# A change to a kernel

A Trainium2 kernel in raw Bass. Each change is traced through the code before it is run; then its result is given, and at the end why.

## The inputs

The reference program's inputs, by name, type and shape:

~~~text
x: float32 [3327, 256]
adj: float32 [3327, 3327]
L0_gnn_W: float32 [256, 256]
L0_gnn_b: float32 [256]
L0_ffn_gate_w: float32 [256, 8]
L0_ffn_gate_b: float32 [8]
L0_ffn_w1: float32 [8, 256, 1024]
L0_ffn_b1: float32 [8, 1024]
L0_ffn_w2: float32 [8, 1024, 256]
L0_ffn_b2: float32 [8, 256]
L1_gnn_W: float32 [256, 256]
L1_gnn_b: float32 [256]
L1_ffn_ln1_g: float32 [256]
L1_ffn_ln1_b: float32 [256]
L1_ffn_ln2_g: float32 [256]
L1_ffn_ln2_b: float32 [256]
L1_ffn_wq: float32 [256, 256]
L1_ffn_bq: float32 [256]
L1_ffn_wk: float32 [256, 256]
L1_ffn_bk: float32 [256]
L1_ffn_wv: float32 [256, 256]
L1_ffn_bv: float32 [256]
L1_ffn_wo: float32 [256, 256]
L1_ffn_bo: float32 [256]
L1_ffn_router_w: float32 [256, 8]
L1_ffn_router_b: float32 [8]
L1_ffn_w1: float32 [8, 256, 1024]
L1_ffn_b1: float32 [8, 1024]
L1_ffn_w2: float32 [8, 1024, 256]
L1_ffn_b2: float32 [8, 256]
~~~

## The kernel

This version passes the check below. Parts that the changes do not touch are left out, as marked.

~~~python
import numpy as np
from contextlib import ExitStack
import concourse.bass as bass
from concourse import mybir
F32 = mybir.dt.float32
F32R = mybir.dt.float32r
BF16 = mybir.dt.bfloat16
I32 = mybir.dt.int32
ALU = mybir.AluOpType
ACT = mybir.ActivationFunctionType
AX = mybir.AxisListType
ds = bass.ds
TOKENS, D, HID, EXPERTS, HEADS = 3327, 256, 1024, 8, 8
P = 128
DK = D // HEADS
NT = -(-TOKENS // P)
NP = NT * P
KT = D // P
HT = HID // P
LAST = TOKENS - (NT - 1) * P
CHUNK = 256
NCH = NP // CHUNK
HALF = NT // 2
TOP_K = 2
CAPACITY = int(np.ceil(TOKENS * 1.6 / EXPERTS))
HG = HEADS // 4
ZERO_COLS = 1024
LN_EPS, GNN_EPS = 1e-5, 1e-8
N_ROWS, N_COLS = 6, 8
def slot_chunks(assigned):
    most = (assigned + EXPERTS * (CHUNK - 1)) // CHUNK
    return most + most % 2
MOE0_CHUNKS = slot_chunks(TOP_K * TOKENS)
MOE1_CHUNKS = slot_chunks(TOKENS)
NAMES = []
def named(name):
    NAMES.append(name)
    return f"{name}_{len(NAMES)}"
class Count:
    def __init__(self, sem):
        self.sem, self.value = sem, 0
    def inc(self, ins):
        ins.then_inc(self.sem, 1)
        self.value += 1
    def settle(self, eng):
        eng.wait_ge(self.sem, self.value)
ROW_RING = 4
def constants(nc, m, t, s):
# ... lines 49 to 53 left out
    with nc.sbuf_tensor(named("adj_rows"), [P, ROW_RING, NP], F32) as adj_rows, \
            nc.sbuf_tensor(named("iota_i"), [P, 64], I32) as iota_i, \
# ... lines 56 to 81 left out
        def _(act):
            for h in range(2):
                act.dma_start(m.x[:, h * HALF:(h + 1) * HALF, :], t["x"][:, h * HALF:(h + 1) * HALF, :]).then_inc(x_loaded[h], 16)
            for dst, src in ((m.wg0, t["W0"]), (m.wg1, t["W1"]), (m.gate, t["gate"]), (m.router, t["router"]),
                             (m.rows, t["rows"]), (m.cols, t["cols"]), (m.bias8, t["bias8"])):
                act.dma_start(dst[:], src).then_inc(loaded, 16)
            act.wait_ge(stats, STATS_MADE)
            act.activation(r.rs[:], r.vr[:], ACT.Sqrt).then_inc(rooted, 1)
            act.wait_ge(loaded, 16 * 7)
        @block.sync
        def _(sp):
            for i in range(NT):
                if i >= ROW_RING:
                    sp.wait_ge(rows_summed, i - ROW_RING + 1)
                sp.dma_start(adj_rows[:, i % ROW_RING, :], t["adj"][i * P:(i + 1) * P, :]).then_inc(rows_loaded[i % ROW_RING], 16)
        @block.vector
        def _(dve):
            def degrees(tiles):
                for i in tiles:
                    dve.wait_ge(rows_loaded[i % ROW_RING], i // ROW_RING * 16 + 16)
                    dve.tensor_reduce(m.deg[:, i:i + 1], adj_rows[:, i % ROW_RING, :], AX.X, ALU.add).then_inc(rows_summed, 1)
# ... lines 103 to 116 left out
STATS_MADE = 2 * NT + 1
class RowStats:
    def __init__(self, nc):
        self.nc, self.stack = nc, ExitStack()
    def __enter__(self):
        def sb(name, shape):
            return self.stack.enter_context(self.nc.sbuf_tensor(named("bn_" + name), shape, F32))
        self.st, self.mv = sb("st", [P, NT, 6]), sb("mv", [P, NT, 2])
        self.rs, self.vr, self.tmp = sb("rs", [P, NT]), sb("vr", [P, NT]), sb("tmp", [P, NT])
        return self
    def __exit__(self, *exc):
        self.stack.close()
def row_moments(dve, c, m, r):
    c.settle(dve)
    for k in range(NT):
        c.inc(dve.bn_aggr(r.mv[:, k, :], r.st[:, k, :]))
    c.settle(dve)
    c.inc(dve.tensor_scalar(r.vr[:], r.mv[:, :, 1], LN_EPS, None, ALU.add))
    dve.tensor_copy(m.mean[:], r.mv[:, :, 0])
# ... lines 136 to 139 left out
        def _(dve):
            c = Count(stats)
            for k in range(NT):
                c.inc(dve.bn_stats(r.st[:, k, :], m.x[:, k, :]))
            row_moments(dve, c, m, r)
            inverse_root(dve, c, rooted, 1, r.rs[:], r.vr[:], r.tmp[:])
            c.inc(dve.tensor_copy(m.rs[:], r.rs[:]))
            c.settle(dve)
        @block.scalar
        def _(act):
            act.wait_ge(stats, STATS_MADE)
            act.activation(r.rs[:], r.vr[:], ACT.Sqrt).then_inc(rooted, 1)
def inverse_root(dve, c, rooted, n, r, w, tmp):
    dve.wait_ge(rooted, n)
    for ins in (lambda: dve.reciprocal(r, r),
                lambda: dve.tensor_tensor(tmp, r, r, ALU.mult),
                lambda: dve.tensor_tensor(tmp, tmp, w, ALU.mult),
                lambda: dve.tensor_scalar(tmp, tmp, -0.5, 1.5, ALU.mult, ALU.add),
                lambda: dve.tensor_tensor(r, r, tmp, ALU.mult)):
        c.inc(ins())
        c.settle(dve)
def inverse_roots(nc, m, s):
    guard, rooted = s("guarded"), s("rooted")
    with nc.sbuf_tensor(named("deg_tmp"), [P, 4, NT], F32) as tmp, nc.Block() as block:
        @block.vector
        def _(dve):
            c = Count(guard)
            c.inc(dve.tensor_scalar(tmp[:, 0, :], m.deg[:], GNN_EPS, None, ALU.add))
            c.inc(dve.tensor_scalar(tmp[:, 1, :], m.deg[:], 1e-34, None, ALU.max))
            c.inc(dve.tensor_scalar(tmp[:, 2, :], m.deg[:], 0.0, None, ALU.is_gt))
            inverse_root(dve, c, rooted, 1, m.dis0[:], tmp[:, 0, :], tmp[:, 3, :])
            inverse_root(dve, c, rooted, 2, m.dis1[:], tmp[:, 1, :], tmp[:, 3, :])
            c.inc(dve.tensor_tensor(m.dis1[:], m.dis1[:], tmp[:, 2, :], ALU.mult))
            c.settle(dve)
        @block.scalar
        def _(act):
            act.wait_ge(guard, 2)
            act.activation(m.dis0[:], tmp[:, 0, :], ACT.Sqrt).then_inc(rooted, 1)
            act.activation(m.dis1[:], tmp[:, 1, :], ACT.Sqrt).then_inc(rooted, 1)
def normalise(nc, m, s, src, dst, keep=None):
    stats, rooted, applied, kept = s("stats"), s("var_rooted"), s("applied"), s("src_kept")
    DVE_SHARE = NT * 3 // 5
    with nc.sbuf_tensor(named("bn_st"), [P, NT, 6], F32) as st, nc.sbuf_tensor(named("bn_mv"), [P, NT, 2], F32) as mv, \
            nc.sbuf_tensor(named("bn_rs"), [P, NT], F32) as rs, nc.sbuf_tensor(named("bn_nb"), [P, NT], F32) as nb, \
            nc.sbuf_tensor(named("bn_vr"), [P, NT], F32) as vr, \
# ... lines 185 to 203 left out
        def _(act):
            act.wait_ge(stats, 2 * NT + 1)
            act.activation(rs[:], vr[:], ACT.Sqrt).then_inc(rooted, 1)
            act.wait_ge(applied, 1)
            if keep is not None:
                act.wait_ge(kept, 16)
            for k in range(DVE_SHARE, NT):
                act.activation(dst[:, k, :], src[:, k, :], ACT.Identity, bias=nb[:, k:k + 1], scale=rs[:, k:k + 1])
            act.drain()
        if keep is not None:
            @block.sync
            def _(sp):
                sp.dma_start(keep, src[:].rearrange("p t d -> p (t d)")).then_inc(kept, 16)
                sp.wait_ge(kept, 16)
def transposed_products(nc, m, s, src, products, take_act, take_dve, n_psum, affine=None, tail_sp=None, on_pool=None):
    turned, copied, multiplied = s("turned"), s("copied"), s("multiplied")
    act_took, dve_took = s("act_took"), s("dve_took")
    with nc.sbuf_tensor(named("xt"), [P, 2, KT, P], F32) as xt, nc.psum_tensor(named("ps_turn"), [P, 2, 512], F32) as ps_turn, \
            nc.psum_tensor(named("ps_prod"), [P, 2, n_psum, 512], F32) as ps, nc.Block() as block:
        @block.tensor
        def _(pe):
            def turn(k):
                if k >= 2:
                    pe.wait_ge(copied, k - 1)
                for j in range(KT):
                    last = pe.transpose(ps_turn[:, k % 2, j * P:(j + 1) * P], src[:, k, j * P:(j + 1) * P], m.ident[:])
                last.then_inc(turned, 1)
            def multiply(k):
                pe.wait_ge(copied, k + 1)
                if k >= 2:
                    pe.wait_ge(act_took, k - 1)
                    pe.wait_ge(dve_took, k - 1)
                products(pe, xt[:, k % 2], ps[:, k % 2]).then_inc(multiplied, 1)
# ... lines 237 to 242 left out
        def _(act):
            def copy(k):
                act.wait_ge(turned, k + 1)
                if k >= 2:
                    act.wait_ge(multiplied, k - 1)
                for j in range(KT):
                    if affine:
                        last = act.activation(xt[:, k % 2, j, :], ps_turn[:, k % 2, j * P:(j + 1) * P], ACT.Identity,
                                              bias=affine[1][:, j:j + 1], scale=affine[0][:, j:j + 1])
                if not affine:
                    last = act.activation(xt[:, k % 2].rearrange("p j n -> p (j n)"), ps_turn[:, k % 2, 0:D], ACT.Copy)
                last.then_inc(copied, 1)
# ... lines 255 to 262 left out
        def _(dve):
            for k in range(NT):
                dve.wait_ge(multiplied, k + 1)
                take_dve(dve, k, ps[:, k % 2], act_took, dve_took)
            dve.wait_ge(dve_took, NT)
        if tail_sp:
            @block.sync
            def _(sp):
                tail_sp(sp, act_took, dve_took)
        if on_pool:
            @block.gpsimd
            def _(pool):
                on_pool(pool)
RCHUNK = 512
PIECE = 2
PIECES = NT // PIECE
PIECE_RING = 4
RAW_RING = 6
def graph_layer(nc, m, t, s, w, dis, bias, relu, slots, chunks):
    widths = [min(RCHUNK, NP - c * RCHUNK) for c in range(-(-NP // RCHUNK))]
    jobs = [(c, pc) for c in range(len(widths)) for pc in range(PIECES)]
    first_row_tile = [c * RCHUNK // P for c in range(len(widths) + 1)]
    first_row_tile[-1] = NT
    PRODUCTS_AT, TAKE_AT = 3, 8
# ... lines 287 to 292 left out
    with ExitStack() as ctx:
        def sb(name, shape, dt=F32):
            return ctx.enter_context(nc.sbuf_tensor(named(name), shape, dt))
# ... lines 296 to 302 left out
        acc = ctx.enter_context(nc.psum_tensor(named("ps_acc"), [P, 2, KT, RCHUNK], F32))
        ps = ctx.enter_context(nc.psum_tensor(named("ps_gnn"), [P, RCHUNK // P, 512], F32))
        block = ctx.enter_context(nc.Block())
        @block.gpsimd
        def _(pool):
            pool.memset(zeros[:], 0.0).then_inc(zero_made, 1)
            pool.wait_ge(zero_made, 1)
            cols = chunks * CHUNK // P * D
            view = slots[0:chunks * CHUNK, :].rearrange("(p n) d -> p (n d)", p=P)
            starts = range(0, cols, ZERO_COLS)
            for n in starts:
                width = min(ZERO_COLS, cols - n)
                pool.dma_start(view[:, n:n + width], zeros[:, 0:width]).then_inc(cleared, 16)
            pool.wait_ge(cleared, 16 * len(starts))
        @block.sync
        def _(sp):
            for g, (c, pc) in enumerate(jobs):
                if g >= RAW_RING:
                    sp.wait_ge(lo_made, g - RAW_RING + 1)
                n = PIECE * widths[c]
                src = t["adjT"][c * PIECES + pc] if widths[c] == RCHUNK else t["adjT_tail"][pc]
                sp.dma_start(raw[:, g % RAW_RING, 0:n], src).then_inc(loaded[g % RAW_RING], 16)
        @block.scalar
        def _(act):
            def evacuate(c):
                n = widths[c]
                act.wait_ge(used, (c + 1) * PIECES)
                if c >= 2:
                    act.wait_ge(multiplied, first_row_tile[c - 1])
                act.activation(sums[:, c % 2, :, 0:n], acc[:, c % 2, :, 0:n], ACT.Copy).then_inc(evacuated, 1)
            for g, (c, pc) in enumerate(jobs):
# ... lines 334 to 341 left out
                act.activation(hi[:, g % PIECE_RING, 0:n], raw[:, g % RAW_RING, 0:n], ACT.Copy).then_inc(hi_made, 1)
                if c and pc == PIECE_RING - 1:
                    evacuate(c - 1)
            evacuate(len(widths) - 1)
        @block.tensor
        def _(pe):
            def rows_times_w(c):
                pe.wait_ge(evacuated, c + 1)
                for i in range(widths[c] // P):
                    if c:
                        pe.wait_ge(taken, first_row_tile[c - 1] + i + 1)
                    for j in range(KT):
                        last = pe.matmul(ps[:, i, 0:D], sums[:, c % 2, j, i * P:(i + 1) * P], w[:, j, :],
                                         start=j == 0, stop=j == KT - 1)
                    last.then_inc(multiplied, 1)
            for g, (c, pc) in enumerate(jobs):
                n = widths[c]
                if c == 0:
                    pe.wait_ge(y_lo_made, PIECE * (pc + 1))
                elif pc == 0 and c >= 2:
                    pe.wait_ge(evacuated, c - 1)
                pe.wait_ge(hi_made, g + 1)
                pe.wait_ge(lo_made, g + 1)
                for a in range(PIECE):
                    k = PIECE * pc + a
                    at = slice(a * n, (a + 1) * n)
                    for j in range(KT):
                        cols = slice(j * P, (j + 1) * P)
                        out = acc[:, c % 2, j, 0:n]
                        pe.matmul(out, y_hi[:, k, cols], hi[:, g % PIECE_RING, at], start=k == 0, stop=False)
                        pe.matmul(out, y_hi[:, k, cols], lo[:, g % PIECE_RING, at], start=False, stop=False)
                        last = pe.matmul(out, y_lo[:, k, cols], hi[:, g % PIECE_RING, at], start=False, stop=k == NT - 1)
                last.then_inc(used, 1)
                if c and pc == PRODUCTS_AT:
                    rows_times_w(c - 1)
            rows_times_w(len(widths) - 1)
        @block.vector
        def _(dve):
            def scale_row_tile(k):
                if k >= 2 * PIECE:
                    dve.wait_ge(y_lo_made, k - 2 * PIECE + 1)
                dve.tensor_scalar(y[:, k % (2 * PIECE), :], m.x[:, k, :], m.mean[:, k:k + 1], factor[:, k:k + 1],
                                  ALU.subtract, ALU.mult).then_inc(t_made, 1)
            def split_row_tile(k):
                dve.wait_ge(y_hi_made, k + 1)
                dve.tensor_tensor(y_lo[:, k, :], y[:, k % (2 * PIECE), :], y_hi[:, k, :].bitcast(F32),
                                  ALU.subtract).then_inc(y_lo_made, 1)
            def take(c):
                for i in range(widths[c] // P):
                    k = first_row_tile[c] + i
                    dve.wait_ge(multiplied, k + 1)
                    if k >= 2:
                        dve.wait_ge(chain, k - 1)
                    dve.scalar_tensor_tensor(tmp[:, k % 2, :], ps[:, i, 0:D], dis[:, k:k + 1], bias,
                                             ALU.mult, ALU.add).then_inc(taken, 1)
                    dve.wait_ge(taken, k + 1)
                    if relu:
                        dve.scalar_tensor_tensor(m.x[:, k, :], tmp[:, k % 2, :], 0.0, m.x[:, k, :], ALU.max, ALU.add).then_inc(chain, 1)
                    else:
                        dve.tensor_tensor(m.x[:, k, :], tmp[:, k % 2, :], m.x[:, k, :], ALU.add).then_inc(chain, 1)
            dve.tensor_tensor(factor[:], m.rs[:], dis[:], ALU.mult).then_inc(scaled, 1)
# ... lines 403 to 405 left out
            for g, (c, pc) in enumerate(jobs):
# ... lines 407 to 413 left out
                dve.tensor_tensor(lo[:, g % PIECE_RING, 0:n], raw[:, g % RAW_RING, 0:n],
                                  hi[:, g % PIECE_RING, 0:n].bitcast(F32), ALU.subtract).then_inc(lo_made, 1)
                if c and pc == TAKE_AT:
                    take(c - 1)
            take(len(widths) - 1)
            dve.wait_ge(chain, NT)
def mixture_routes(nc, m, s, bias, top, capacity, chunks, slot_sets, weights, idle_pool=None):
    c_act, c_dve, c_pe = s("route_exp"), s("route_dve"), s("route_sums")
    with ExitStack() as ctx:
        def sb(name, shape, dt=F32):
            return ctx.enter_context(nc.sbuf_tensor(named("rt_" + name), shape, dt))
# ... lines 425 to 433 left out
        ps = ctx.enter_context(nc.psum_tensor(named("ps_rank"), [P, 2, 512], F32))
        block = ctx.enter_context(nc.Block())
        W = NT * EXPERTS
        rounds = 1 if capacity is None else 2
        def over_experts(a):
            return a.rearrange("p (t a) -> p t a", a=1).broadcast_to([P, NT, EXPERTS])
        def by_expert(a):
            return a.rearrange("p (a e) -> p a e", a=1).broadcast_to([P, NT, EXPERTS])
        @block.vector
        def _(dve):
            c = Count(c_dve)
            def do(ins):
                c.inc(ins)
                c.settle(dve)
            up = m.iota[:, 1:EXPERTS + 1]
            do(dve.tensor_tensor(mask[:], m.logits[:], by_expert(bias), ALU.add))
            do(dve.tensor_reduce(best[:], mask[:], AX.X, ALU.max))
            do(dve.tensor_tensor(key[:], mask[:], over_experts(best[:]), ALU.subtract))
            dve.wait_ge(c_act, 1)
# ... lines 453 to 455 left out
            def first_of(values, hot):
                do(dve.tensor_reduce(best[:], values[:], AX.X, ALU.max))
                do(dve.tensor_tensor(key[:], values[:], over_experts(best[:]), ALU.is_equal))
                do(dve.tensor_tensor(key[:], key[:], by_expert(m.falling[:]), ALU.mult))
                do(dve.tensor_reduce(total[:], key[:], AX.X, ALU.max))
                do(dve.tensor_tensor(hot[:], key[:], over_experts(total[:]), ALU.is_equal))
            do(dve.tensor_scalar(m.falling[:], m.iota[:, 0:EXPERTS], -1.0, float(EXPERTS), ALU.mult, ALU.add))
# ... lines 463 to 468 left out
            def ranks():
                mask_at.append(c.value)
                dve.wait_ge(c_pe, len(mask_at))
                do(dve.memset(carry[:, 0, :], 0.0))
                for k in range(NT):
                    do(dve.tensor_tensor(carry[:, k + 1, :], carry[:, k, :],
                                         ps[:, 1, k * EXPERTS:(k + 1) * EXPERTS], ALU.add))
                do(dve.tensor_tensor(rank[:], carry[:, 0:NT, :],
                                     ps[:, 0, 0:W].rearrange("p (t e) -> p t e", e=EXPERTS), ALU.add))
            do(dve.tensor_tensor(mask[:], hots[0][:], hots[1][:], ALU.add))
            do(dve.tensor_tensor(mask[:], mask[:], over_experts(m.real[:]), ALU.mult))
            ranks()
            if capacity is not None:
                do(dve.scalar_tensor_tensor(key[:], rank[:], float(capacity), mask[:], ALU.is_lt, ALU.mult))
                do(dve.tensor_tensor(key[:], key[:], by_expert(up), ALU.mult))
                do(dve.tensor_reduce(best[:], key[:], AX.X, ALU.max))
                do(dve.tensor_scalar(weights[0][:], best[:], 0.0, None, ALU.is_gt))
                do(dve.tensor_tensor(mask[:], key[:], over_experts(best[:]), ALU.is_equal))
                do(dve.tensor_tensor(mask[:], mask[:], over_experts(weights[0][:]), ALU.mult))
                ranks()
                rows_of, ok = [mask], weights[0]
            else:
                rows_of, ok = hots, m.real
            do(dve.tensor_tensor(steps[:], carry[:, NT, :].rearrange("p (e a) -> p e a", a=1).broadcast_to([P, EXPERTS, NCH]),
# ... lines 493 to 514 left out
            def _(pool):
                idle_pool()
        @block.scalar
        def _(act):
            act.wait_ge(c_dve, 3)
            act.activation(prob[:], key[:], ACT.Exp).then_inc(c_act, 1)
        @block.tensor
        def _(pe):
            for r in range(rounds):
                pe.wait_ge(c_dve, mask_at[r])
                flat = mask[:].rearrange("p t e -> p (t e)")
                pe.matmul(ps[:, 0, 0:W], m.before[:], flat, start=True, stop=True)
                pe.matmul(ps[:, 1, 0:W], m.ones[:], flat, start=True, stop=True).then_inc(c_pe, 1)
def mixture_scatter(nc, m, s, rows, slots, puts):
    sent = s("rows_sent")
    with nc.Block() as block:
        @block.gpsimd
        def _(pool):
            for put in puts:
                for k in range(NT):
                    pool.indirect_dma_start(out=slots, out_offset=bass.IndirectOffsetOnAxis(put[:, k:k + 1], 0),
                                            in_=rows[:, k, :], in_offset=None).then_inc(sent, 16)
            pool.wait_ge(sent, 16 * NT * len(puts))
def expert_layers(nc, m, t, s, layer, chunks, slots, results):
    loaded = [s("expert_loaded0"), s("expert_loaded1")]
# ... lines 540 to 546 left out
    TT = CHUNK // P
    W = KT * HID
    PAIRS = HT // 2
    with ExitStack() as ctx:
        def sb(name, shape, dt=F32):
            return ctx.enter_context(nc.sbuf_tensor(named("ex_" + name), shape, dt))
# ... lines 553 to 558 left out
        ps_t = ctx.enter_context(nc.psum_tensor(named("ps_ex_t"), [P, KT, 512], F32))
        ps_h = ctx.enter_context(nc.psum_tensor(named("ps_ex_h"), [P, 4, 512], F32))
        ps_o = ctx.enter_context(nc.psum_tensor(named("ps_ex_o"), [P, TT, 512], F32))
        block = ctx.enter_context(nc.Block())
        def each_chunk(eng, one):
            with eng.Fori(0, chunks // 2 - 1) as i:
                one(i * 2, 0, True)
                one(i * 2 + 1, 1, True)
            one(chunks - 2, 0, True)
            one(chunks - 1, 1, False)
        @block.sync
        def _(sp):
            with sp.Fori(0, chunks // 2) as i:
                for k in range(2):
                    n = i * 2 + k
                    sp.wait_ge(weights_lo, n * 2 + 2)
                    e = sp.value_load(m.owner[0:1, ds(n, 1)], min_val=0, max_val=EXPERTS - 1)
                    sp.dma_start(rows[:, k], slots[ds(i * 2 * CHUNK + k * CHUNK, CHUNK), :].rearrange("(a p) d -> p a d", p=P)).then_inc(loaded[k], 16)
                    for dst, src in ((w[:, k, 0, :], w1_d), (w[:, k, 1, :], w2_d)):
                        sp.dma_start(dst, src[ds(e, 1)].rearrange("a p n -> (a p) n")).then_inc(loaded[k], 16)
                    sp.wait_ge(out_made, n + 1)
                    for dst, src in ((b1[:, k, :], b1_d), (b2[:, k, :], b2_d)):
                        sp.dma_start(dst, src[ds(e, 1)].rearrange("a p n -> (a p) n")).then_inc(bias_loaded[k], 16)
        def arrived(eng, n, k):
            eng.wait_ge(loaded[k], n * 24 + (48 - 24 * k))
        @block.tensor
        def _(pe):
            def turn(n, k):
                arrived(pe, n, k)
                for a in range(TT):
                    for j in range(KT):
                        last = pe.transpose(ps_t[:, j, a * P:(a + 1) * P], rows[:, k, a, j * P:(j + 1) * P], m.ident[:])
                last.then_inc(turned, 1)
            def three(out, hi, lo, by_hi, by_lo, start, stop):
                pe.matmul(out, hi, by_hi, start=start, stop=False)
                pe.matmul(out, hi, by_lo, start=False, stop=False)
                return pe.matmul(out, lo, by_hi, start=False, stop=stop)
            turn(0, 0)
            def one(n, k, has_next):
# ... lines 598 to 621 left out
            def prepare(n, k):
                act.wait_ge(turned, n + 1)
                act.activation(rt_hi[:], ps_t[:, :, 0:CHUNK], ACT.Copy).then_inc(rows_hi, 1)
                arrived(act, n, k)
                for layer in range(2):
                    act.activation(w_hi[:, k, layer, :], w[:, k, layer, :], ACT.Copy).then_inc(weights_hi, 1)
            prepare(0, 0)
            def one(n, k, has_next):
                act.wait_ge(bias_loaded[k], n * 16 + (32 - 16 * k))
                for h in range(HT):
                    act.wait_ge(hidden_ps, n * HT + (h + 1))
                    if h % 2 == 0:
                        act.wait_ge(hidden_lo, n * PAIRS + (h // 2 + 1))
                    act.activation(hid[:, h, :], ps_h[:, h % 4, 0:CHUNK], ACT.Gelu, bias=b1[:, k, h:h + 1]).then_inc(gelu_made, 1)
                if has_next:
                    prepare(n + 1, 1 - k)
# ... lines 638 to 644 left out
            def prepare(n, k):
                dve.wait_ge(rows_hi, n + 1)
                dve.tensor_tensor(rt_lo[:], ps_t[:, :, 0:CHUNK], rt_hi[:].bitcast(F32), ALU.subtract).then_inc(rows_lo, 1)
                for layer in range(2):
                    dve.wait_ge(weights_hi, n * 2 + (layer + 1))
                    dve.tensor_tensor(w_lo[:, k, layer, :], w[:, k, layer, :], w_hi[:, k, layer, :].bitcast(F32),
                                      ALU.subtract).then_inc(weights_lo, 1)
# ... lines 652 to 670 left out
        def _(pool):
            pool.sem_inc(res_free, 2)
            with pool.Fori(0, chunks // 2) as i:
                for k in range(2):
                    n = i * 2 + k
                    pool.wait_ge(out_made, n + 3)
                    pool.dma_start(results[ds(i * 2 * CHUNK + k * CHUNK, CHUNK), :].rearrange("(a p) d -> p a d", p=P),
                                   res[:, k]).then_inc(stored[k], 16)
                    pool.wait_ge(stored[k], i * 16 + 16)
                    pool.sem_inc(res_free, 1)
def mixture_gather(nc, m, s, results, gets, weights, x):
    RING = 4
    come = [s(f"row_come{k}") for k in range(RING)]
    added = s("row_added")
    with nc.sbuf_tensor(named("got"), [P, RING, D], F32) as got, nc.Block() as block:
        jobs = [(k, c) for k in range(NT) for c in range(len(gets))]
        @block.gpsimd
        def _(pool):
            for n, (k, c) in enumerate(jobs):
                if n >= RING:
                    pool.wait_ge(added, n - RING + 1)
                pool.indirect_dma_start(out=got[:, n % RING, :], out_offset=None, in_=results,
                                        in_offset=bass.IndirectOffsetOnAxis(gets[c][:, k:k + 1], 0)).then_inc(come[n % RING], 16)
        @block.vector
        def _(dve):
            for n, (k, c) in enumerate(jobs):
                dve.wait_ge(come[n % RING], 16 * (n // RING) + 16)
                if n:
                    dve.wait_ge(added, n)
                dve.scalar_tensor_tensor(x[:, k, :], got[:, n % RING, :], weights[c][:, k:k + 1], x[:, k, :],
                                         ALU.mult, ALU.add).then_inc(added, 1)
            dve.wait_ge(added, len(jobs))
def gate_logits(nc, m, s, src, w):
    def products(pe, xt, ps):
        for j in range(KT):
            last = pe.matmul(ps[:, 0, 0:EXPERTS], xt[:, j, :], w[:, j, :], start=j == 0, stop=j == KT - 1)
        return last
    def take_act(act, k, ps, took):
        act.activation(m.logits[:, k, :], ps[:, 0, 0:EXPERTS], ACT.Copy).then_inc(took, 1)
    def take_dve(dve, k, ps, act_took, took):
        dve.sem_inc(took, 1)
    transposed_products(nc, m, s, src, products, take_act, take_dve, 1)
def mixture(nc, m, t, s, layer, src, gate, bias, capacity, chunks, slots, results, x, idle_pool=None):
    n_rows = TOP_K if capacity is None else 1
    with ExitStack() as ctx:
        def sb(name, shape, dt=F32):
            return ctx.enter_context(nc.sbuf_tensor(f"mx{layer}_" + name, shape, dt))
        slot_sets = [(sb(f"put{c}", [P, NT], I32), sb(f"get{c}", [P, NT], I32)) for c in range(n_rows)]
        weights = [sb(f"weight{c}", [P, NT]) for c in range(n_rows)]
        gate_logits(nc, m, s, src, gate)
        mixture_routes(nc, m, s, bias, TOP_K, capacity, chunks, slot_sets, weights, idle_pool)
        mixture_scatter(nc, m, s, src, slots, [put for put, _ in slot_sets])
        expert_layers(nc, m, t, s, layer, chunks, slots, results)
        mixture_gather(nc, m, s, results, [get for _, get in slot_sets], weights, x)
def project(nc, m, t, s):
    loaded, kept, bias_added = s("qkv_loaded"), [s("qk_kept0"), s("qk_kept1")], s("bias_added")
    G = 2 * HG
    with nc.sbuf_tensor(named("wqk"), [P, 2, KT, D], F32) as wqk, nc.sbuf_tensor(named("wv"), [P, KT, D], F32) as wv, \
            nc.sbuf_tensor(named("qk_hi"), [P, 2, G, P], F32R) as hi, nc.sbuf_tensor(named("qk_lo"), [P, 2, G, P], F32R) as lo:
        with nc.Block() as block:
            @block.sync
            def _(sp):
                sp.dma_start(wqk[:, 0], t["wq"]).then_inc(loaded, 16)
                sp.dma_start(wqk[:, 1], t["wk"]).then_inc(loaded, 16)
                sp.dma_start(wv[:], t["wv"]).then_inc(loaded, 16)
                sp.wait_ge(loaded, 48)
        def products(pe, xt, ps):
            for g in range(G):
                for j in range(KT):
                    pe.matmul(ps[:, 0, g * P:(g + 1) * P], wqk[:, g // HG, j, g % HG * P:(g % HG + 1) * P], xt[:, j, :],
                              start=j == 0, stop=j == KT - 1)
            for j in range(KT):
                last = pe.matmul(ps[:, 1, 0:D], xt[:, j, :], wv[:, j, :], start=j == 0, stop=j == KT - 1)
            return last
        def take_act(act, k, ps, took):
            if k >= 2:
                act.wait_ge(kept[k % 2], k // 2 * 32)
            for g in range(G):
                last = act.activation(hi[:, k % 2, g, :], ps[:, 0, g * P:(g + 1) * P], ACT.Identity,
                                      bias=m.cols[:, 4 + g:5 + g])
            last.then_inc(took, 1)
        def take_dve(dve, k, ps, act_took, took):
            dve.tensor_tensor(m.xhat[:, k, :], ps[:, 1, 0:D], m.rows[:, 4, :], ALU.add)
            dve.wait_ge(act_took, k + 1)
            for g in range(G):
                last = dve.scalar_tensor_tensor(lo[:, k % 2, g, :], ps[:, 0, g * P:(g + 1) * P], m.cols[:, 4 + g:5 + g],
                                                hi[:, k % 2, g, :].bitcast(F32), ALU.add, ALU.subtract)
            last.then_inc(took, 1)
        def store(sp, act_took, dve_took):
            for k in range(NT):
                sp.wait_ge(act_took, k + 1)
                sp.wait_ge(dve_took, k + 1)
                for n, part in enumerate((hi, lo)):
                    sp.dma_start(m.qk[n, :, :, k * P:(k + 1) * P].rearrange("g p n -> p g n"),
                                 part[:, k % 2].bitcast(F32)).then_inc(kept[k % 2], 16)
            for k in range(2):
                sp.wait_ge(kept[k], 16 * NT)
        def add_output_bias(pool):
            pool.tensor_tensor(m.x[:], m.x[:], m.rows[:, 5:6, :].broadcast_to([P, NT, D]), ALU.add).then_inc(bias_added, 1)
            pool.wait_ge(bias_added, 1)
        transposed_products(nc, m, s, m.xhat, products, take_act, take_dve, 2,
                            affine=(m.cols[:, 0:2], m.cols[:, 2:4]), tail_sp=store, on_pool=add_output_bias)
KEYS = 512
STACK = 3 * DK
FOUR = 4
QT = CHUNK // P
RING = 6
POOL_TILES = [i * 23 // 13 for i in range(14)]
POOL_ADDS = len(POOL_TILES) - 1
CYCLES = NT // 2
BLOCKS = HG * NCH
MAX_AHEAD, ROW_AT, DIVIDE_AT, OUT_AT = 19, 9, 1, 4
K_PIECES = [(0, 7), (7, 14), (14, 20), (20, NT)]
def attention_jobs():
    jobs = {}
    count = 0
    full = [("max", qt, hp, kc) for kc in range(NP // KEYS) for qt in range(QT) for hp in range(2)]
    full += [("tail", 0, hp, NP // KEYS) for hp in range(2)]
    for cycle in range(-MAX_AHEAD, BLOCKS * CYCLES + OUT_AT + 1):
        now = []
        ahead, j = divmod(cycle + MAX_AHEAD, CYCLES)
        if ahead < BLOCKS:
            now += [(kind, ahead, qt, hp, kc) for kind, qt, hp, kc in full[2 * j:2 * j + 2]]
        g, c = divmod(cycle, CYCLES)
        if c == ROW_AT and 0 <= g + 1 < BLOCKS:
            now.append(("row", g + 1, 0, 0, 0))
        if c == OUT_AT and g >= 1:
            now.append(("out", g - 1, 0, 0, 0))
        jobs[cycle] = [(count + n,) + job for n, job in enumerate(now)]
        count += len(now)
    return jobs
def attend(nc, m, t, s):
    jobs = attention_jobs()
    flat = [job for cycle in sorted(jobs) for job in jobs[cycle]]
    last_max = {job[2]: job[0] for job in flat if job[1] == "tail"}
    freed_by_act = [sum(job[1] == "row" for job in flat[:n + 1]) for n in range(len(flat))]
    UNITS = 2 * NT
    S_BANKS = 3
    scale = float(DK) ** -0.5
    k_loaded = [s(f"k_loaded{p}") for p in range(len(K_PIECES))]
    keys_loaded, queries_loaded = [s("keys_loaded0"), s("keys_loaded1")], [s("queries_loaded0"), s("queries_loaded1")]
    q_loaded, wo_loaded = [s("q_loaded0"), s("q_loaded1")], s("wo_loaded")
    ones_row = s("ones_row")
    scored, exped, used = s("scored"), s("exped"), s("probs_used")
    x_made, x_free, max_made, rows_made = s("x_made"), s("x_free"), s("max_made"), s("rows_made")
    pool_added, summed, evacuated, context = s("pool_added"), s("summed"), s("evacuated"), s("context")
    with ExitStack() as ctx:
        def sb(name, shape, dt=F32):
            return ctx.enter_context(nc.sbuf_tensor(named("at_" + name), shape, dt))
        def pb(name, shape):
            return ctx.enter_context(nc.psum_tensor("ps_" + name, shape, F32))
        kst, qst = sb("kst", [STACK + 1, FOUR, NP], F32R), sb("qst", [STACK + 1, 2, FOUR, CHUNK], F32R)
        keys, queries = sb("keys", [P, HG, NP], F32R), sb("queries", [P, 2, CHUNK], F32R)
        probs, wo = sb("probs", [P, RING, FOUR, CHUNK]), sb("wo", [P, HG, D])
        pool_sum = sb("pool_sum", [P, 2, FOUR, CHUNK])
        part_max, maxima = sb("part_max", [P, 2, FOUR, QT, NP // KEYS + 1]), sb("maxima", [P, FOUR * QT], BF16)
        oz, rden, cx = sb("oz", [P, 2, CHUNK]), sb("rden", [P, CHUNK]), sb("cx", [P, CHUNK])
        ps_s, ps_oz = pb("s", [P, S_BANKS, 2, CHUNK]), pb("oz", [P, 2, CHUNK])
        ps_x = pb("x", [P, 4, KEYS])
        block = ctx.enter_context(nc.Block())
        @block.sync
        def _(sp):
            def load_stack(hg, piece):
                cols = slice(K_PIECES[piece][0] * P, K_PIECES[piece][1] * P)
                for r, part in enumerate((0, 0, 1)):
                    sp.dma_start(kst[r * DK:(r + 1) * DK, :, cols].bitcast(F32),
                                 m.qk[part, HG + hg, :, cols].rearrange("(h p) n -> p h n", p=DK)).then_inc(k_loaded[piece], 16)
            def load_keys(hg):
                sp.dma_start(keys[:, hg, :].bitcast(F32), m.qk[0, HG + hg]).then_inc(keys_loaded[hg], 16)
            def load_queries(g):
                hg, b = divmod(g, NCH)
                if g >= 2:
                    sp.wait_ge(x_made, last_max[g - 2] + 1)
                sp.dma_start(queries[:, g % 2, :].bitcast(F32), m.qk[0, hg, :, b * CHUNK:(b + 1) * CHUNK]).then_inc(queries_loaded[g % 2], 16)
            def load_query_stack(g):
                hg, b = divmod(g, NCH)
                if g >= 2:
                    sp.wait_ge(scored, (g - 1) * UNITS)
                for r, part in enumerate((0, 1, 0)):
                    sp.dma_start(qst[r * DK:(r + 1) * DK, g % 2, :, :].bitcast(F32),
                                 m.qk[part, hg, :, b * CHUNK:(b + 1) * CHUNK].rearrange("(h p) n -> p h n", p=DK)).then_inc(q_loaded[g % 2], 16)
# ... lines 852 to 854 left out
            load_query_stack(0)
            for piece in range(len(K_PIECES)):
                load_stack(0, piece)
            load_query_stack(1)
            sp.dma_start(wo[:], t["wo"]).then_inc(wo_loaded, 16)
            load_keys(1)
            load_queries(2)
            for g in range(2, BLOCKS):
                if g + 1 < BLOCKS and g != NCH + 1:
                    load_queries(g + 1)
                load_query_stack(g)
# ... lines 866 to 872 left out
        def _(pool):
            pool.memset(kst[STACK:STACK + 1].bitcast(F32), 1.0).then_inc(ones_row, 1)
            for g in range(BLOCKS):
                for n, k in enumerate(POOL_TILES[1:], 1):
                    tile = g * NT + k
                    pool.wait_ge(exped, 2 * tile + 2)
                    if n == 1:
                        if g >= 2:
                            pool.wait_ge(summed, g - 1)
                        pool.tensor_tensor(pool_sum[:, g % 2], probs[:, (g * NT + POOL_TILES[0]) % RING], probs[:, tile % RING],
                                           ALU.add).then_inc(pool_added, 1)
                    else:
                        pool.wait_ge(pool_added, g * POOL_ADDS + n - 1)
                        pool.tensor_tensor(pool_sum[:, g % 2], pool_sum[:, g % 2], probs[:, tile % RING], ALU.add).then_inc(pool_added, 1)
        @block.tensor
        def _(pe):
            def scores(g, k):
                hg = g // NCH
                for n, (start, _) in enumerate(K_PIECES):
                    if k == start and g % NCH == 0:
                        pe.wait_ge(k_loaded[n], 48 * (hg + 1))
                for j in range(2):
                    unit = (g * NT + k) * 2 + j
                    if unit >= S_BANKS:
                        pe.wait_ge(exped, unit - S_BANKS + 1)
                    for hh in range(2):
                        last = pe.matmul(ps_s[:, unit % S_BANKS, hh, :], kst[:, 2 * j + hh, k * P:(k + 1) * P],
                                         qst[:, g % 2, 2 * j + hh, :], start=True, stop=True)
                    last.then_inc(scored, 1)
            def shares(source, rows, stop):
                for h in range(FOUR):
                    last = pe.matmul(ps_oz[h * DK:(h + 1) * DK, 1, :], m.ones[0:rows, 0:DK], source[0:rows, h, :],
                                     start=False, stop=stop, skip_group_check=True)
                return last
            def values(g, k):
                hg, tile = g // NCH, g * NT + k
                rows = LAST if k == NT - 1 else P
                pe.wait_ge(exped, 2 * tile + 2)
                if k == 0 and g:
                    pe.wait_ge(evacuated, g)
                for h in range(FOUR):
                    last = pe.matmul(ps_oz[h * DK:(h + 1) * DK, 0, :], m.xhat[0:rows, k, (hg * FOUR + h) * DK:(hg * FOUR + h + 1) * DK],
                                     probs[0:rows, tile % RING, h, :], start=k == 0, stop=k == NT - 1, skip_group_check=True)
                if k not in POOL_TILES:
                    last = shares(probs[:, tile % RING], rows, False)
                last.then_inc(used, 1)
            def close(g):
                pe.wait_ge(pool_added, (g + 1) * POOL_ADDS)
                shares(pool_sum[:, g % 2], P, True).then_inc(summed, 1)
            def run(job):
                u, kind, g, qt, hp, kc = job
                pair = u % 2 * 2
                if u >= 2 and flat[u - 2][1] == "row":
                    pe.wait_ge(rows_made, freed_by_act[u - 2])
                elif u >= 2:
                    pe.wait_ge(x_free, u - 1 - freed_by_act[u - 2])
                if kind == "max":
                    if qt == hp == kc == 0:
                        pe.wait_ge(queries_loaded[g % 2], g // 2 * 16 + 16)
                        pe.wait_ge(keys_loaded[g // NCH], 16)
                    for hh in range(2):
                        at = slice((2 * hp + hh) * DK, (2 * hp + hh + 1) * DK)
                        last = pe.matmul(ps_x[:, pair + hh, :], queries[at, g % 2, qt * P:(qt + 1) * P],
                                         keys[at, g // NCH, kc * KEYS:(kc + 1) * KEYS], start=True, stop=True)
                elif kind == "tail":
                    for q in range(QT):
                        for hh in range(2):
                            at = slice((2 * hp + hh) * DK, (2 * hp + hh + 1) * DK)
                            last = pe.matmul(ps_x[:, pair + hh, q * CHUNK:q * CHUNK + NP - kc * KEYS], queries[at, g % 2, q * P:(q + 1) * P],
                                             keys[at, g // NCH, kc * KEYS:NP], start=True, stop=True)
                elif kind == "row":
                    pe.wait_ge(max_made, g + 1)
                    for h in range(FOUR):
                        for q in range(QT):
                            last = pe.matmul(ps_x[STACK:STACK + 1, pair + h // 2, h % 2 * CHUNK + q * P:h % 2 * CHUNK + (q + 1) * P],
                                             maxima[:, h * QT + q:h * QT + q + 1], m.ident_b[:], start=True, stop=True)
                else:
                    pe.wait_ge(context, 2 * (g + 1))
                    for q in range(QT):
                        last = pe.matmul(ps_x[:, pair + q, 0:D], cx[:, q * P:(q + 1) * P], wo[:, g // NCH, :], start=True, stop=True)
                last.then_inc(x_made, 1)
            pe.wait_ge(ones_row, 1)
            pe.wait_ge(wo_loaded, 16)
            for cycle in sorted(jobs):
                g, c = divmod(cycle, CYCLES)
                if 0 <= g < BLOCKS:
                    if c == 0:
                        pe.wait_ge(q_loaded[g % 2], g // 2 * 48 + 48)
# ... lines 961 to 963 left out
                for job in jobs[cycle]:
                    run(job)
                if g >= 0 and c:
                    if g < BLOCKS:
                        values(g, 2 * c - 2)
                        values(g, 2 * c - 1)
                elif g >= 1:
                    values(g - 1, NT - 2)
                    values(g - 1, NT - 1)
                    close(g - 1)
        @block.scalar
        def _(act):
            def exponentials(g, k):
                tile = g * NT + k
                if tile >= RING:
                    act.wait_ge(used, tile - RING + 1)
                    before, kb = divmod(tile - RING, NT)
                    if kb in POOL_TILES:
                        act.wait_ge(pool_added, before * POOL_ADDS + max(1, POOL_TILES.index(kb)))
                for j in range(2):
                    act.wait_ge(scored, 2 * tile + j + 1)
                    act.activation(probs[:, tile % RING, 2 * j:2 * j + 2], ps_s[:, (2 * tile + j) % S_BANKS], ACT.Exp,
                                   scale=scale).then_inc(exped, 1)
            for cycle in sorted(jobs):
                g, c = divmod(cycle, CYCLES)
                if 0 <= g < BLOCKS:
                    exponentials(g, 2 * c)
                    exponentials(g, 2 * c + 1)
                for u, kind, block_of, *_ in jobs[cycle]:
                    if kind == "row":
                        act.wait_ge(x_made, u + 1)
                        act.activation(qst[STACK:STACK + 1, block_of % 2, :, :].rearrange("p h n -> p (h n)"),
                                       ps_x[STACK:STACK + 1, u % 2 * 2:u % 2 * 2 + 2, :].rearrange("p a n -> p (a n)"),
                                       ACT.Copy, scale=-1.0).then_inc(rows_made, 1)
                if g >= 1 and c == 0:
                    act.wait_ge(summed, g)
                    if g >= 2:
                        act.wait_ge(context, 2 * (g - 1))
                    act.activation(oz[:], ps_oz[:], ACT.Copy).then_inc(evacuated, 1)
        @block.vector
        def _(dve):
            def take(job):
                u, kind, g, qt, hp, kc = job
                pair, heads = slice(u % 2 * 2, u % 2 * 2 + 2), slice(2 * hp, 2 * hp + 2)
                dve.wait_ge(x_made, u + 1)
                if kind == "max":
                    if qt == hp == kc == 0 and g >= 2:
                        dve.wait_ge(max_made, g - 1)
                    dve.tensor_reduce(part_max[:, g % 2, heads, qt, kc], ps_x[:, pair, :], AX.X, ALU.max).then_inc(x_free, 1)
                elif kind == "tail":
                    both = ps_x[:, pair, :].rearrange("p a (q n) -> p a q n", q=QT)
                    dve.tensor_reduce(part_max[:, g % 2, heads, :, kc], both[:, :, :, 0:TOKENS - kc * KEYS], AX.X, ALU.max).then_inc(x_free, 1)
                    if hp == 1:
                        dve.wait_ge(x_free, u + 1 - freed_by_act[u])
                        dve.tensor_reduce(maxima[:], part_max[:, g % 2].rearrange("p h q k -> p (h q) k"), AX.X, ALU.max).then_inc(max_made, 1)
                else:
                    b = g % NCH * QT
                    dve.tensor_tensor(m.x[:, b:b + QT, :], ps_x[:, pair, 0:D], m.x[:, b:b + QT, :], ALU.add).then_inc(x_free, 1)
            for cycle in sorted(jobs):
                g, c = divmod(cycle, CYCLES)
                for job in jobs[cycle]:
                    if job[1] != "row":
                        take(job)
                if g >= 1 and c == DIVIDE_AT:
                    dve.wait_ge(evacuated, g)
                    if g >= 2:
                        dve.wait_ge(context, 2 * g - 2)
                    dve.reciprocal(rden[:], oz[:, 1, :]).then_inc(context, 1)
                    dve.wait_ge(context, 2 * g - 1)
                    dve.tensor_tensor(cx[:], oz[:, 0, :], rden[:], ALU.mult).then_inc(context, 1)
            dve.wait_ge(x_free, len(flat) - freed_by_act[-1])
def attention(nc, m, t, s):
    normalise(nc, m, s, m.x, m.x, keep=m.x_kept)
    normalise(nc, m, s, m.x, m.xhat)
    project(nc, m, t, s)
    attend(nc, m, t, s)
def second_mixture(nc, m, t, s):
    normalise(nc, m, s, m.x, m.xhat)
    scaled, loaded, added = s("ln2_scaled"), s("x_back"), s("back_added")
    with nc.sbuf_tensor(named("x_back"), [P, NT, D], F32) as back, nc.Block() as block:
        @block.sync
        def _(sp):
            sp.dma_start(back[:].rearrange("p t d -> p (t d)"), m.x_kept).then_inc(loaded, 16)
        @block.gpsimd
        def _(pool):
            pool.wait_ge(loaded, 16)
            pool.tensor_tensor(m.x[:], m.x[:], back[:], ALU.add).then_inc(added, 1)
            pool.wait_ge(added, 1)
        @block.vector
        def _(dve):
            dve.tensor_tensor(m.xhat[:], m.xhat[:], m.rows[:, 2:3, :].broadcast_to([P, NT, D]), ALU.mult).then_inc(scaled, 1)
            dve.wait_ge(scaled, 1)
            dve.tensor_tensor(m.xhat[:], m.xhat[:], m.rows[:, 3:4, :].broadcast_to([P, NT, D]), ALU.add).then_inc(scaled, 1)
            dve.wait_ge(scaled, 2)
    mixture(nc, m, t, s, 1, m.xhat, m.router, m.bias8[:, 1, :], CAPACITY, MOE1_CHUNKS, m.slots1, m.results1, m.x)
class Memory:
    def __init__(self, nc, ctx):
        def sb(name, shape, dt=F32):
            return ctx.enter_context(nc.sbuf_tensor("k_" + name, shape, dt))
        def dram(name, shape):
            return nc.dram_tensor(name, shape, F32).ap()
        self.pool_dma = []
        self.x, self.xhat = sb("x", [P, NT, D]), sb("xhat", [P, NT, D])
        self.ident, self.ident_b = sb("ident", [P, P]), sb("ident_b", [P, P], BF16)
        self.ones, self.before = sb("ones", [P, P]), sb("before", [P, P])
        self.real, self.token, self.token_f = sb("real", [P, NT]), sb("token", [P, NT], I32), sb("token_f", [P, NT])
        self.iota, self.falling = sb("iota", [P, 64]), sb("falling", [P, EXPERTS])
# ... lines 1071 to 1082 left out
def program(nc, t, out, phases="gnn0 moe0 gnn1 att moe1"):
    NAMES.clear()
    with ExitStack() as ctx:
        used = [0]
        def stage():
            taken = []
            def sem(name):
                used[0] += 1
                taken.append(nc.alloc_semaphore(f"{name}_{used[0]}"))
                return taken[-1]
            return taken, sem
# ... lines 1094 to 1097 left out
        if "gnn0" in phases:
            graph_layer(nc, m, t, s, m.wg0, m.dis0, m.rows[:, 0, :], False, m.slots0, MOE0_CHUNKS)
        if "moe0" in phases:
            _, s = stage()
            normalise(nc, m, s, m.x, m.xhat)
            mixture(nc, m, t, s, 0, m.xhat, m.gate, m.bias8[:, 0, :], None, MOE0_CHUNKS, m.slots0, m.results0, m.x,
                    idle_pool=lambda: nc.clear_and_free_semaphores([x for x in first if x is not m.pool_dma[0]]))
        if "gnn1" in phases:
            _, s = stage()
# ... lines 1107 to 1118 left out
            def _(sp):
                sp.dma_start(out, m.x[:]).then_inc(put, 16)
                sp.wait_ge(put, 16)
# ... lines 1122 to 1133 left out
    def by_feature(w):
        return w.reshape(KT, P, -1).transpose(1, 0, 2)
# ... lines 1136 to 1150 left out
def kernel(**inputs):
    import concourse.bacc as bacc
    from concourse.bass_utils import run_bass_kernel_spmd
    nc = bacc.Bacc("TRN2", target_bir_lowering=False, num_devices=1)
    arrays = host_layout(inputs)
    t = {n: nc.dram_tensor(n, a.shape, F32, kind="ExternalInput").ap() for n, a in arrays.items()}
    out = nc.dram_tensor("out", (P, NT, D), F32, kind="ExternalOutput").ap()
    program(nc, t, out)
    r = run_bass_kernel_spmd(nc, [arrays], core_ids=[0])
    return r.results[0]["out"].transpose(1, 0, 2).reshape(NP, D)[:TOKENS]
~~~

## The check

Each version is built for the chip and then run in the instruction-level simulator with its race detector on. The run must end, and the outputs must be finite and agree with the reference within bounds. A version can fail by a data race, a semaphore race, a deadlock, NaN or inf, wrong values, a read of memory that it has not written, or a refusal by the build. The simulator fills memory that was never written with NaN and refuses most reads of bytes that still belong to an earlier tile. The race detector takes semaphore waits and drains, with what follows from them, as order. Queue order serves between TensorE's matmuls and transposes, except in the row-tile case below; on another engine it does not order a compute instruction's write after an earlier compute instruction's read, whatever the distance. It also counts as data races, when nothing orders them, two engines on one PSUM bank and 32-partition quadrant, reads included; two matmuls from different row tiles of one tiling mode into one bank and quadrant; and two Pool instructions in which different Q7 cores both read or both write the same 16 partitions, the cores being counted from each operand's start partition. A wait on an engine's compute instruction covers its earlier compute instructions. Most reads of SBUF or PSUM bytes last written under another tensor's name are refused, padding included.

## Change 1, to the kernel above

~~~diff
--- before.py
+++ after.py
@@ -777,6 +777,7 @@
 RING = 6
 POOL_TILES = [i * 23 // 13 for i in range(14)]
 POOL_ADDS = len(POOL_TILES) - 1
+DVE_TILES = [2, 6, 9, 13, 16, 20]
 CYCLES = NT // 2
 BLOCKS = HG * NCH
 MAX_AHEAD, ROW_AT, DIVIDE_AT, OUT_AT = 19, 9, 1, 4
@@ -813,6 +814,7 @@
     ones_row = s("ones_row")
     scored, exped, used = s("scored"), s("exped"), s("probs_used")
     x_made, x_free, max_made, rows_made = s("x_made"), s("x_free"), s("max_made"), s("rows_made")
+    dve_added = s("dve_added")
     pool_added, summed, evacuated, context = s("pool_added"), s("summed"), s("evacuated"), s("context")
     with ExitStack() as ctx:
         def sb(name, shape, dt=F32):
@@ -822,7 +824,7 @@
         kst, qst = sb("kst", [STACK + 1, FOUR, NP], F32R), sb("qst", [STACK + 1, 2, FOUR, CHUNK], F32R)
         keys, queries = sb("keys", [P, HG, NP], F32R), sb("queries", [P, 2, CHUNK], F32R)
         probs, wo = sb("probs", [P, RING, FOUR, CHUNK]), sb("wo", [P, HG, D])
-        pool_sum = sb("pool_sum", [P, 2, FOUR, CHUNK])
+        pool_sum, dve_sum = sb("pool_sum", [P, 2, FOUR, CHUNK]), sb("dve_sum", [P, FOUR, CHUNK])
         part_max, maxima = sb("part_max", [P, 2, FOUR, QT, NP // KEYS + 1]), sb("maxima", [P, FOUR * QT], BF16)
         oz, rden, cx = sb("oz", [P, 2, CHUNK]), sb("rden", [P, CHUNK]), sb("cx", [P, CHUNK])
         ps_s, ps_oz = pb("s", [P, S_BANKS, 2, CHUNK]), pb("oz", [P, 2, CHUNK])
@@ -913,11 +915,13 @@
                 for h in range(FOUR):
                     last = pe.matmul(ps_oz[h * DK:(h + 1) * DK, 0, :], m.xhat[0:rows, k, (hg * FOUR + h) * DK:(hg * FOUR + h + 1) * DK],
                                      probs[0:rows, tile % RING, h, :], start=k == 0, stop=k == NT - 1, skip_group_check=True)
-                if k not in POOL_TILES:
+                if k not in POOL_TILES and k not in DVE_TILES:
                     last = shares(probs[:, tile % RING], rows, False)
                 last.then_inc(used, 1)
             def close(g):
                 pe.wait_ge(pool_added, (g + 1) * POOL_ADDS)
+                pe.wait_ge(dve_added, (g + 1) * (len(DVE_TILES) - 1))
+                shares(dve_sum[:], P, False)
                 shares(pool_sum[:, g % 2], P, True).then_inc(summed, 1)
             def run(job):
                 u, kind, g, qt, hp, kc = job
@@ -980,6 +984,8 @@
                     before, kb = divmod(tile - RING, NT)
                     if kb in POOL_TILES:
                         act.wait_ge(pool_added, before * POOL_ADDS + max(1, POOL_TILES.index(kb)))
+                    if kb in DVE_TILES:
+                        act.wait_ge(dve_added, before * (len(DVE_TILES) - 1) + max(1, DVE_TILES.index(kb)))
                 for j in range(2):
                     act.wait_ge(scored, 2 * tile + j + 1)
                     act.activation(probs[:, tile % RING, 2 * j:2 * j + 2], ps_s[:, (2 * tile + j) % S_BANKS], ACT.Exp,
@@ -1019,11 +1025,27 @@
                 else:
                     b = g % NCH * QT
                     dve.tensor_tensor(m.x[:, b:b + QT, :], ps_x[:, pair, 0:D], m.x[:, b:b + QT, :], ALU.add).then_inc(x_free, 1)
+            def add(g, k):
+                n, tile = DVE_TILES.index(k), g * NT + k
+                done = g * (len(DVE_TILES) - 1) + n - 1
+                dve.wait_ge(exped, 2 * tile + 2)
+                if done:
+                    dve.wait_ge(dve_added, done)
+                if n == 1:
+                    if g:
+                        dve.wait_ge(summed, g)
+                    dve.tensor_tensor(dve_sum[:], probs[:, (g * NT + DVE_TILES[0]) % RING], probs[:, tile % RING], ALU.add).then_inc(dve_added, 1)
+                else:
+                    dve.tensor_tensor(dve_sum[:], dve_sum[:], probs[:, tile % RING], ALU.add).then_inc(dve_added, 1)
             for cycle in sorted(jobs):
                 g, c = divmod(cycle, CYCLES)
                 for job in jobs[cycle]:
                     if job[1] != "row":
                         take(job)
+                if 0 <= g < BLOCKS:
+                    for k in (2 * c - 2, 2 * c - 1):
+                        if k in DVE_TILES[1:]:
+                            add(g, k)
                 if g >= 1 and c == DIVIDE_AT:
                     dve.wait_ge(evacuated, g)
                     if g >= 2:
~~~

### Trace

1. The diff, hunk by hunk.
- `DVE_TILES = [2, 6, 9, 13, 16, 20]`: a new list of key tiles.
- `dve_added = s("dve_added")`: a new semaphore.
- `dve_sum`: a new SBUF tensor [P, 4, 256] F32, one copy, 4096 bytes per partition.
- `values`: PE drops `shares` for the DVE tiles. `close`: a wait on `dve_added`, and a new `shares(dve_sum[:], P, False)` into `ps_oz[..., 1, :]`.
- `exponentials` on ACT: a wait on `dve_added` before a `probs` slot is rewritten.
- DVE: `add(g, k)` reads `probs`, writes `dve_sum`, and is called after `take` of the same cycle.

2. Constants by hand. NT = 26, NP = 3328, CYCLES = 13, BLOCKS = 2 * 13 = 26. POOL_TILES = 0, 1, 3, 5, 7, 8, 10, 12, 14, 15, 17, 19, 21, 23. The DVE tiles 2, 6, 9, 13, 16, 20 do not meet them. PE keeps 4, 11, 18, 22, 24, 25, so every tile is counted once. Tile 25, with 127 real rows, stays on PE, so no padded row enters `dve_sum`.

3. Is there room? The printed tensors of `attend` with `m.x` and `m.xhat`: x, xhat and keys take 3 * 26624 = 79872; kst 53248; qst 8192; queries 2048; probs 24576; wo 2048; pool_sum 8192; dve_sum 4096; part_max 448; oz, rden and cx 4096; maxima a few bytes. That is about 186.8 thousand bytes. Part of `Memory` is left out, so the total cannot be formed; the growth is 4 KiB. Nothing printed points to a refusal.

4. Are the new operands legal? `dve_sum[:]` and `probs[:, slot]` are SBUF F32, both [P, 4, 256], starting at partition 0 on the Vector engine. `shares` indexes `source[0:rows, h, :]`, which fits [P, 4, 256]. The first add writes `dve_sum` from two `probs` slots, so no byte is read before it is written.

5. Which counts does `add` use? With 5 adds per block, k=6 in g=0 has n=1 and done=0, so it has no `dve_added` wait and brings the count to 1. k=9 waits 1, k=13 waits 2, k=16 waits 3, k=20 waits 4, ending at 5. In g=1, k=6 waits 5 and `summed` >= 1. `close(g)` waits 5(g+1). These counts agree, and the chain of waits orders the read after write on `dve_sum`, which DVE's in-order queue alone would not make safe.

6. Can the overwrite of `dve_sum` in block g race with PE's read in `close(g-1)`? `dve.wait_ge(summed, g)` covers it: the increment sits on the last matmul of `close(g-1)`, and MATMULs complete in program order. No race there.

7. Do the slots of `probs` hold long enough? Tile 2 is in slot 2, read by the add for k=6, and rewritten by the exponentials of tile 8. ACT there computes divmod(2, 26) = (0, 2) and waits `dve_added` >= max(1, 0) = 1. Tile 6 in slot 0 is rewritten by tile 12 with max(1, 1) = 1. Tile 9 goes to tile 15 with 2; tile 20 to tile 26 with 5. The protection is right in value. What remains is whether the waited-for adds can run early enough.

8. Where does each add stand in the DVE stream? `for k in (2 * c - 2, 2 * c - 1)` places k=6 at c=4, k=9 at c=5, k=13 at c=7, k=16 at c=9, k=20 at c=11. ACT rewrites their slots in tile 8 (c=4), tile 15 (c=7), tile 19 (c=9), tile 22 (c=11) and tile 26 (next block, c=0). The later adds:
- k=9 at c=5 is needed by ACT at c=7.
- k=13 at c=7 is needed at c=9.
- k=16 at c=9 is needed at c=11.
- k=20 at c=11 is needed at the next c=0.

Each has two cycles of slack. Only the first pair has its add at c=4 and its need at c=4.

9. What does DVE wait for before the add of k=6 in g=0? It first does `take(job)` for every job of cycle 4. There `divmod(4 + 19, 13)` = (1, 10), so ahead=1 < 26 and `full[20:22]` gives two "max" jobs (24 "max" and 2 "tail" entries make 26, two per cycle). Each `take` begins with `dve.wait_ge(x_made, u + 1)`. So the add stands behind the PE matmuls of cycle 4's jobs.

10. What does PE do in cycle 4 before those jobs? Lines 961 to 963 are left out, directly before `for job in jobs[cycle]: run(job)`. No printed line calls `scores`, and everything after `run(job)` in the loop is printed without it. The calls must therefore be in those lines, ahead of `run(job)`. ACT's cycle 4 uses tiles 8 and 9 and PE's `values` there uses tiles 6 and 7, so the fitting calls are for tiles 2c and 2c+1. The exact arguments are inferred.

11. `scores(0, 8)` and `scores(0, 9)` with S_BANKS = 3: unit 16 waits `exped` >= 14, unit 17 waits 15, unit 18 waits 16, unit 19 waits 17. Tiles 0 to 7 give 16 increments. The seventeenth is the exponential of unit 16, tile 8, j=0. So PE cannot finish `scores(0, 9)`, nor reach `run(job)` of cycle 4, until ACT has done the first half of tile 8.

12. Can ACT do that half? Tile 8 waits `used` >= 3, met by `values(0, 2)` at PE cycle 2. Then comes the new `act.wait_ge(dve_added, 1)`, placed before `for j in range(2)`, so both halves stand behind it. The value 1 comes only from the add for k=6.

13. The ring closes: ACT (tile 8) needs `dve_added` 1; DVE needs `x_made` of cycle 4's first job; PE reaches that job only after unit 19, which needs `exped` 17; that is ACT's tile 8. Could PE be ahead with `x_made`? Counts follow the job numbers u, and cycle 4's jobs are issued only in cycle 4. Could DVE pass? The `take` precedes the `add` in one stream, and its wait blocks what follows. No timing opens the ring.

14. Correction check on Pool: it waits only on `exped`, `summed` and its own count, and tile 7's add needs `exped` 16, which is available. It increments neither `dve_added` nor `x_made`, so it does not help.

15. Does anything fail earlier? Before cycle 4 no new access runs: the first `dve_sum` write is the blocked add, and no value is finished. The earlier phases are untouched. The `shares` group in `ps_oz` bank column 1 still follows `values` with `start=k == 0`, so the accumulation order is kept.

16. Weighing: races, counts and operands close; the circular wait in block 0, cycle 4, is met on every schedule. The one reservation is the unseen call lines, whose place before `run(job)` is forced by the print. The forecast is that the run stops in `attend` with ACT, PE and DVE waiting on one another.

Verdict before the run: it deadlocks (chance of passing: 4 in 100).

### Result

The version deadlocked.

~~~text
DeadlockException: Deadlock detected!
simulate(): machine quiescent with 45 timeline(s) still parked — deadlock:
  core 0 I-10139: parked on SemWait { wait: SyncWait { sync_type: semaphore, id: 188, ant_name: Some("exped_120"), wait_mode: sem_ge_imm, wait_value: Some(17), wait_reg: None }, receive_overhead_ns: 29 }
  core 0 I-20882: parked on SemWait { wait: SyncWait { sync_type: semaphore, id: 194, ant_name: Some("dve_added_126"), wait_mode: sem_ge_imm, wait_value: Some(1), wait_reg: None }, receive_overhead_ns: 4 }
  core 0 I-24959: parked on SemWait { wait: SyncWait { sync_type: semaphore, id: 190, ant_name: Some("x_made_122"), wait_mode: sem_ge_imm, wait_value: Some(48), wait_reg: None }, receive_overhead_ns: 7 }
[cut]
~~~

## Trying a fix

Step 13 found this ring. PE's `exped` 17 is unit 19 of `scores(0, 9)`; ACT's `dve_added` 1 guards tile 8; DVE's `x_made` 48 is `take` of job 47, cycle 4's first, ahead of `add(0, 6)`. The adds must precede their cycle's takes.

~~~diff
--- before.py
+++ after.py
@@ -1040,11 +1040,11 @@
             for cycle in sorted(jobs):
                 g, c = divmod(cycle, CYCLES)
-                for job in jobs[cycle]:
-                    if job[1] != "row":
-                        take(job)
                 if 0 <= g < BLOCKS:
                     for k in (2 * c - 2, 2 * c - 1):
                         if k in DVE_TILES[1:]:
                             add(g, k)
+                for job in jobs[cycle]:
+                    if job[1] != "row":
+                        take(job)
                 if g >= 1 and c == DIVIDE_AT:
                     dve.wait_ge(evacuated, g)
~~~

An add at the head of cycle c needs only exponentials of cycle c-1, earlier adds and, for k=6, `summed` from c=0. So `dve_added` reaches 1 before cycle 4's scores are needed. Takes now wait behind adds, but no add needs a PE job of its own cycle, and the out job at c=4 still finds its bank freed. Counts and space are unchanged. A race or wrong value hidden by the early stop is the remaining, small risk. Chance of passing: 93 in 100.

The patched version passed the check.

The run confirms that the ring is gone and that the check finds no second fault; the patched version was not run on a chip. The patch cures the fault, adds no wait and keeps all six tiles. It gives up the takes' place ahead of the adds in five cycles of a block. "The adds must precede their cycle's takes" is too wide: only k=6 needs it. The lines that call `scores` are left out, but in the printed code only unit 19, in `scores(0, 9)`, waits for `exped` 17.

## Why change 1 failed

The rule comes from the code and the message: a wait blocks everything behind it in its engine's stream, so a release has to stand ahead of any wait that depends on it. The Trainium skill's big-picture page gives each engine its own instruction stream, synchronised only through semaphores, so a chip would hang too (not run). The kernel before the change had no `dve_added` wait.

The trace in hindsight. Steps 8 to 13 decided it, and they hold: the add and its need both fall in cycle 4, behind a `take` that needs PE, which needs ACT.

Step 10 rested on left-out lines: the place and arguments of the `scores` calls were inferred. The message bears out that PE was parked in `scores(0, 9)`, since no other printed wait asks for `exped` 17. The question of room left open in step 3 is settled, since the patched version built and ran; the total itself stays unknown. The clean findings of steps 5 to 7 on counts and overwrites fit the pass of the patched version, which keeps that code. The trace named no second fault, and the run showed none.

To carry over. When an added consumer must release a ring slot and sits on an engine that first serves other jobs of the same cycle, compare the cycle of its release with the cycle in which the slot is rewritten. Then follow the waits ahead of it back through the other engines.
